# A change to a kernel

A Trainium2 kernel in raw Bass. Each change is traced through the code before it is run; then its result is given, and at the end why.

## The inputs

From the reference program:

~~~python
kernel_name = 'mk_seq_postln_d1_jaxref_r8_13f5da'
~~~

The reference program's inputs, by name, type and shape:

~~~text
L0_attn_hidden_states: float32 [2, 512, 512]
L0_attn_w_in: float32 [1284, 512]
L0_attn_conv_w: float32 [768, 4]
L0_attn_conv_b: float32 [768]
L0_attn_A_log: float32 [4]
L0_attn_D: float32 [4]
L0_attn_dt_bias: float32 [4]
L0_attn_w_out: float32 [512, 512]
L0_attn_ln1_w: float32 [512]
L0_attn_ln2_w: float32 [512]
L0_attn_gate_w: float32 [1792, 512]
L0_attn_up_w: float32 [1792, 512]
L0_attn_down_w: float32 [512, 1792]
L0_ffn_w_gate: float32 [8, 170, 64]
L0_ffn_w_up: float32 [8, 170, 64]
L0_ffn_w_down: float32 [8, 64, 170]
~~~

## The kernel

This version passes the check below. Parts that the changes do not touch are left out, as marked.

~~~python
from contextlib import ExitStack
import numpy as np
import concourse.bass as bass
from concourse import mybir
F32 = mybir.dt.float32
F32R = mybir.dt.float32r
BF16 = mybir.dt.bfloat16
ALU = mybir.AluOpType
ACT = mybir.ActivationFunctionType
P = 128
BATCH, SEQ, D = 2, 512, 512
TOK = BATCH * SEQ
TILES = TOK // P
CPB = SEQ // P
KT = D // P
HEADS = 4
CONV = 6
TAPS = 4
INTER = 1792
NJ = INTER // P
EPS = 1e-5
CARRIED = TILES - BATCH
OCT = 8
OD = D // OCT
OH = 170
OR = P // OCT
OM = -(-OH // OR)
# ... lines 28 to 33 stand in the diff
C_CB = C_CW + CONV * TAPS
C_ALOG = C_CB + CONV
C_D = C_ALOG + HEADS
C_DTB = C_D + HEADS
C_WDT = C_DTB + HEADS
C_END = C_WDT + KT * HEADS
# ... lines 40 to 52 left out
def build(nc, x_rows, params, ln_rows, w_stream, w_out, oct_raw, out):
    sign = octonion_signs()
    with ExitStack() as ctx:
# ... lines 56 to 59 left out
        xr = sb("xr", [P, TILES, D])
        AH = sb("AH", [P, KT, TOK], F32R)
        AL = sb("AL", [P, KT, TOK], F32R)
        ident = sb("ident", [P, P])
# ... lines 64 to 72 left out
        asum = sb("asum", [P, 3])
        gbuf = sb("gbuf", [P, 2, SEQ])
        late = ExitStack()
        wraw = sb("wraw", [P, 2, 2 * D], F32, late)
        WH = sb("WH", [P, 2, 2 * D], F32R, late)
        WL = sb("WL", [P, 2, 2 * D], F32R, late)
        mix = ExitStack()
        ZT = sb("ZT", [P, KT, TOK], F32, mix)
# ... lines 81 to 83 left out
        WOH = sb("WOH", [P, KT, D], F32R, mix)
        WOL = sb("WOL", [P, KT, D], F32R, mix)
        xn = sb("xn", [P, 2, D], F32, mix)
        pre = sb("pre", [P, 2, SEQ], F32, mix)
        junk = sb("junk", [P, D], F32, mix)
        wdtH = sb("wdtH", [P, KT, HEADS], F32R, mix)
        wdtL = sb("wdtL", [P, KT, HEADS], F32R, mix)
        U = sb("U", [P, P], F32, mix)
        ones = sb("ones", [P, P], F32, mix)
# ... lines 93 to 111 left out
        first = ExitStack()
        dtT = sb("dtT", [HEADS, TOK], F32, first)
        first.close()
        LT = sb("LT", [P, TILES, HEADS, P], F32, mix)
        EC = sb("EC", [P, CARRIED, HEADS, P], F32, mix)
# ... lines 117 to 123 left out
        S = sb("S", [P, HEADS, P], F32, mix)
# ... lines 125 to 130 left out
        FH = sb("FH", [P, OM, TOK], F32R)
        FL = sb("FL", [P, OM, TOK], F32R)
        GU = sb("GU", [P, 2, KT, OCT * OHP], F32R)
        DN = sb("DN", [P, OCT, OM, OD], F32R)
        ps = [ctx.enter_context(nc.psum_tensor(f"ps{n}", [P, D], F32)) for n in range(8)]
        gu_table = nc.dram_tensor("gu_table", (2, P, 4, 2, OHP), F32, kind="Internal").ap()
        dn_table = nc.dram_tensor("dn_table", (2, P, OM * OD), F32, kind="Internal").ap()
        x_in = [sem(f"x_in{n}") for n in range(4)]
        par_in, ln_in = sem("par_in"), [sem("ln_in1"), sem("ln_in2")]
        w_in = [sem(f"w_in{n}") for n in range(2)]
        wo_in = sem("wo_in")
        oct_in = sem("oct_in")
        table_out = sem("table_out")
        gu_in, dn_in = sem("gu_in"), sem("dn_in")
# ... lines 145 to 147 left out
        w_hi, w_lo = sem("w_hi"), sem("w_lo")
        wo_hi, wo_lo = sem("wo_hi"), sem("wo_lo")
        sq1, r1, xn1, tr1, hi1, lo1 = (sem(n) for n in ("sq1", "r1", "xn1", "tr1", "hi1", "lo1"))
        sq2, r2, xn2, tr2, hi2, lo2 = (sem(n) for n in ("sq2", "r2", "xn2", "tr2", "hi2", "lo2"))
        wdt_hi, wdt_lo = sem("wdt_hi"), sem("wdt_lo")
        proj, conv0, tap, conv_act, z_act = (sem(n) for n in ("proj", "conv0", "tap", "conv_act", "z_act"))
        dt_ps, sp_exp, sp = sem("dt_ps"), sem("sp_exp"), sem("sp")
        abs_sum, abs_ps, tern, th = sem("abs_sum"), sem("abs_ps"), sem("tern"), sem("th")
        dtT_ps, dtT_in = sem("dtT_ps"), sem("dtT_in")
        r_made, lt_ps, ec_ps, xb_ps, cb_ps = (sem(n) for n in ("r_made", "lt_ps", "ec_ps", "xb_ps", "cb_ps"))
        lt_exp, ec_exp, xb_rows, att, ends = (sem(n) for n in ("lt_exp", "ec_exp", "xb_rows", "att", "ends"))
# ... lines 159 to 164 left out
        x_new, tr3, hi3, lo3 = sem("x_new"), sem("tr3"), sem("hi3"), sem("lo3")
        fgate_ps, fup_ps, fgate_act, funit, f_hi, f_lo = (
            sem(n) for n in ("fgate_ps", "fup_ps", "fgate_act", "funit", "f_hi", "f_lo"))
# ... lines 168 to 171 left out
        def f(ap):
            return ap.bitcast(F32)
        def tile(n):
            return slice(n * P, (n + 1) * P)
        def half(n):
            return slice(n * SEQ, (n + 1) * SEQ)
# ... lines 178 to 181 left out
        IN_UNITS = IN_BLOCKS * 4
        CONV_UNITS = CONV * 2
        def in_unit(u):
            return u // 4, (u // 2) % 2, u % 2
        def n_states(c):
            return sum(1 for e in range(c) if e % CPB < CPB - 1)
        def n_carried(c):
            return sum(1 for e in range(c) if e % CPB)
        SP_ALL = 12 + SERIES
        def residual(pool, c):
            pool.wait_ge(h_rows, c + 1)
            pool.tensor_tensor(xr[:, c, :], xr[:, c, :], hrow[:, c % 2, :], ALU.add).then_inc(res1, 1)
# ... lines 194 to 197 left out
        def down_loads(jj, parity):
            first = 16 * w_loads(IN_BLOCKS + NJ + parity)
            return 8 * (jj - parity) + first
        def w_loads(n):
            return n // 2 + 1 + (1 if n >= IN_BLOCKS else 0)
        def wo_loads(e):
            return (IN_BLOCKS + e) // 2 + 1
        def wait_w_used(eng, n):
            if n < 0:
                return
            eng.wait_ge(proj, 4 * (n + 1))
        def hi_of(act, i, ready, done, bank):
            act.wait_ge(ready, i + 1)
            act.activation(AH[:, :, tile(i)], bank[:, :].rearrange("p (t q) -> p t q", t=KT), ACT.Copy
                           ).then_inc(done, 1)
        def lo_of(dve, i, hi, done, bank):
            dve.wait_ge(hi, i + 1)
            dve.tensor_tensor(AL[:, :, tile(i)], bank[:, :].rearrange("p (t q) -> p t q", t=KT),
                              f(AH[:, :, tile(i)]), ALU.subtract).then_inc(done, 1)
        block = ctx.enter_context(nc.Block())
        @block.sync
        def _(sync):
            def load_w(n):
                if n >= 2:
                    sync.wait_ge(w_lo, n - 1)
                sync.dma_start(wraw[:, n % 2, :], w_stream[n]).then_inc(w_in[n % 2], 16)
            def load_x(n):
                sync.dma_start(xr[:, 2 * n:2 * n + 2, :],
                               x_rows[2 * n * P:2 * (n + 1) * P, :].rearrange("(i p) d -> p i d", p=P)
# ... lines 227 to 234 stand in the diff
            load_w(1)
            sync.dma_start(oraw[:, :, :], oct_raw.rearrange("m p n -> p m n")).then_inc(oct_in, 16)
            sync.dma_start(ln_row[:, 1, :], ln_rows[:, 1, :]).then_inc(ln_in[1], 16)
            for n in range(2, IN_BLOCKS):
                load_w(n)
            sync.wait_ge(tern, 3)
            for s, t in enumerate((tpos, oraw)):
                for g in range(2):
                    sync.dma_start(gu_table[s, :, :, g, :], t[:, g, :].rearrange("p (j o) -> p j o", j=4)
                                   ).then_inc(table_out, 16)
                sync.dma_start(dn_table[s], t[:, 2, :]).then_inc(table_out, 16)
            for e in range(2):
                n = IN_BLOCKS + e
                sync.wait_ge(w_lo, n - 1)
                sync.dma_start(wraw[:, n % 2, :], w_out[e]).then_inc(w_in[n % 2], 16)
            for n in range(IN_BLOCKS, IN_BLOCKS + 2):
                sync.wait_ge(wo_lo, n - IN_BLOCKS + 1)
                sync.dma_start(wraw[:, n % 2, :], w_stream[n]
                               ).then_inc(w_in[n % 2], 16)
            sync.wait_ge(lo2, TILES)
            sync.wait_ge(res1, TILES)
            sync.wait_ge(table_out, 96)
            todo = [(i, k) for i in range(OCT) for k in range(OCT)]
            for n in range(IN_BLOCKS + 2, STREAM):
                load_w(n)
                for i, k in todo[:8]:
                    s, j = int(sign[i][k] < 0), i ^ k
                    sync.dma_start(f(GU[64 * (i % 2):64 * (i % 2) + 64, :, i // 2, OHP * k:OHP * (k + 1)]),
                                   gu_table[s, 64 * (j // 4):64 * (j // 4) + 64, j % 4]).then_inc(gu_in, 16)
# ... lines 264 to 268 left out
            for n in range(TILES):
                sync.wait_ge(y_rows, n + 1)
                sync.dma_start(out[tile(n), :], xr[:, n, :]).then_inc(y_out, 16)
            sync.wait_ge(y_out, 16 * TILES)
        @block.gpsimd
        def _(pool):
            pool.memset(ones[:, :], 1.0).then_inc(zeroed, 1)
            pool.memset(ident[:, :], 0.0).then_inc(zeroed, 1)
# ... lines 277 to 281 left out
            pool.affine_select(out=ident[:, :], in_=ident[:, :], compare_op=ALU.not_equal, fill=1.0,
# ... lines 283 to 287 left out
            pool.affine_select(out=U[:, :], in_=ones[:, :], compare_op=ALU.is_ge, fill=0.0,
                               base=0, pattern=[[1, P]], channel_multiplier=-1).then_inc(masks, 1)
            pool.affine_select(out=strict[:, :], in_=ones[:, :], compare_op=ALU.is_gt, fill=0.0,
                               base=0, pattern=[[-1, P]], channel_multiplier=1).then_inc(masks, 1)
            def split_w(n):
                pool.wait_ge(w_hi, n + 1)
                pool.tensor_tensor(WL[:, n % 2, :], wraw[:, n % 2, :], f(WH[:, n % 2, :]), ALU.subtract
                                   ).then_inc(w_lo, 1)
# ... lines 296 to 299 left out
                pool.wait_ge(eps_added[which], i + 1)
                pool.tensor_tensor(rstd[:, which, i:i + 1], rstd[:, which, i:i + 1], half_pow[:, 0:1], ALU.pow
                                   ).then_inc(r, 1)
            def rln_of(i, ve, re):
                pool.wait_ge(ve, i + 1)
# ... lines 305 to 312 stand in the diff
                    pool.wait_ge(lt_ps, c - 1)
                    pool.wait_ge(ec_ps, max(1, n_carried(c - 1)))
                pool.tensor_tensor(RH[:, c % 2], over_heads(U[:, :]), heads(f(aH[:, c, :])), ALU.mult
                                   ).then_inc(r_made, 1)
                pool.tensor_tensor(RL[:, c % 2], over_heads(U[:, :]), heads(f(aL[:, c, :])), ALU.mult
                                   ).then_inc(r_made, 1)
            def state_inputs(c):
                if c % CPB:
# ... lines 321 to 323 left out
                if c % CPB < CPB - 1:
                    pool.wait_ge(xb_rows, c + 1)
                    if c >= 2:
                        pool.wait_ge(s_ps, n_states(c - 1))
# ... lines 328 to 342 stand in the diff
                pool.tensor_tensor(WOL[:, 2 * e:2 * e + 2, :].rearrange("p t n -> p (t n)"),
                                   wraw[:, (IN_BLOCKS + e) % 2, :],
                                   f(WOH[:, 2 * e:2 * e + 2, :].rearrange("p t n -> p (t n)")), ALU.subtract
                                   ).then_inc(wo_lo, 1)
            pool.wait_ge(ends, 2)
            pool.wait_ge(table_out, 96)
            state_inputs(0)
            for k in range(TILES):
# ... lines 351 to 353 left out
                pool.tensor_tensor(AL[:, :, tile(k)], yg[:, k % 2], f(AH[:, :, tile(k)]), ALU.subtract
# ... lines 355 to 358 left out
                if k in (3, 4):
                    split_w(IN_BLOCKS + k - 3)
            rstd_of(1, TILES - 1, sq2, r2)
            residual(pool, TILES - 1)
            with pool.Fori(IN_BLOCKS + 2, STREAM - 1, 2) as n:
                for e in range(2):
                    pool.wait_ge(w_hi, n + e + 1)
                    slot = (IN_BLOCKS + e) % 2
                    pool.tensor_tensor(WL[:, slot, :], wraw[:, slot, :], f(WH[:, slot, :]), ALU.subtract
                                       ).then_inc(w_lo, 1)
            split_w(STREAM - 1)
            for i in range(TILES):
                rln_of(i, var_ready[0], rln_ready[0])
            for n in range(2 * OM):
                hf, m = divmod(n, OM)
                pool.wait_ge(f_hi, n + 1)
                pool.tensor_tensor(FL[:, m, half(hf)], gbuf[:, n % 2, :], f(FH[:, m, half(hf)]), ALU.subtract
                                   ).then_inc(f_lo, 1)
            for i in range(TILES):
                rln_of(i, var_ready[1], rln_ready[1])
        @block.scalar
        def _(act):
            def w_hi_of(n):
# ... lines 382 to 399 stand in the diff
                act.wait_ge(proj, u + 1)
                if u >= 2:
                    act.wait_ge(conv_act, u - 1)
                act.activation(pre[:, u % 2, :], ps[u % 6][:, :], ACT.Identity,
                               bias=par[:, C_CB + 2 * b + g:C_CB + 2 * b + g + 1],
                               scale=cw[:, 2 * b + g, TAPS - 1:TAPS]).then_inc(conv0, 1)
            def conv_silu(u):
                b, hf, g = in_unit(u)
                act.wait_ge(tap, (TAPS - 1) * (u + 1))
                act.activation(XBC[:, 2 * b + g, half(hf)], pre[:, u % 2, :], ACT.Silu).then_inc(conv_act, 1)
            act.wait_ge(par_in, 16)
            for u in range(CONV_UNITS):
                if u == 4:
                    w_hi_of(2)
                if u == 8:
                    w_hi_of(3)
                if u == 3:
                    for hf in range(BATCH):
                        act.wait_ge(dtT_ps, hf + 1)
                        act.activation(dtT[:, half(hf)], ps[6 + hf][0:HEADS, :], ACT.Copy).then_inc(dtT_in, 1)
                if u == 6:
                    act.wait_ge(sp, 2)
                    act.activation(sp_e[:, :, :], sp_s[:, :, :], ACT.Exp).then_inc(sp_exp, 1)
                    act.activation(negA[:, :], par[:, C_ALOG:C_ALOG + HEADS], ACT.Exp).then_inc(sp_exp, 1)
                if u == 9:
                    act.wait_ge(oct_in, 16)
                    for n in range(3):
                        if n:
                            act.wait_ge(abs_sum, n)
                        act.activation(tpos[:, 0, :], oraw[:, n, :], ACT.Abs,
                                       accum_out=asum[:, n:n + 1]).then_inc(abs_sum, 1)
# ... lines 431 to 433 left out
            conv_silu(CONV_UNITS - 1)
            def decays(c):
                act.wait_ge(lt_ps, c + 1)
                act.activation(LT[:, c].rearrange("p h q -> p (h q)"), ps[6][:, :], ACT.Exp).then_inc(lt_exp, 1)
                if c % CPB:
                    n = n_carried(c)
                    act.wait_ge(ec_ps, n + 1)
                    act.activation(EC[:, n].rearrange("p h q -> p (h q)"), ps[7][:, :], ACT.Exp
                                   ).then_inc(ec_exp, 1)
            def z_silu(u):
# ... lines 444 to 462 stand in the diff
                    act.wait_ge(y_ps, c - 1)
                    act.wait_ge(s_ps, n_states(c - 1))
                act.activation(XBr[:, c % 2].rearrange("p a q -> p (a q)"), ps[2][:, 0:2 * P], ACT.Copy
                               ).then_inc(xb_rows, 1)
            def norm2(i):
                act.wait_ge(h_rows, i + 1)
                if i:
                    act.wait_ge(sq2, i)
                else:
# ... lines 472 to 479 stand in the diff
                if k + 1 < TILES:
                    rows_xb(k + 1)
                act.wait_ge(y_gate, k + 1)
                if k == 0:
                    act.wait_ge(proj, IN_UNITS)
                act.activation(AH[:, :, tile(k)], yg[:, k % 2], ACT.Copy).then_inc(y_hi, 1)
                if k >= 1:
                    norm2(k - 1)
                if k in (1, 2):
                    w_hi_of(IN_BLOCKS + k - 1)
            hi_of(act, TILES - 3, tr2, hi2, ps[7])
            norm2(TILES - 1)
            hi_of(act, TILES - 2, tr2, hi2, ps[7])
            def gate(t, r):
# ... lines 494 to 497 left out
            def next_w_hi(t, e):
                slot = (IN_BLOCKS + e) % 2
                act.wait_ge(w_in[slot], 16 * (t + w_loads(IN_BLOCKS + 2 + e)))
                act.wait_ge(up_ps, 4 * t + 3 + e)
                act.activation(WH[:, slot, :], wraw[:, slot, :], ACT.Copy).then_inc(w_hi, 1)
            gate(0, 0)
            gate(0, 1)
            hi_of(act, TILES - 1, tr2, hi2, ps[7])
            gate(0, 2)
            next_w_hi(0, 0)
            gate(0, 3)
            next_w_hi(0, 1)
            with act.Fori(1, NJ // 2 - 1) as t:
                gate(t, 0)
                gate(t, 1)
                gate(t, 2)
                next_w_hi(t, 0)
                gate(t, 3)
                next_w_hi(t, 1)
            def first_h_hi(hf):
                for j in range(2):
                    act.activation(AH[:, j, half(hf)], hraw[:, j, half(hf)], ACT.Copy).then_inc(h_hi, 1)
            t = NJ // 2 - 1
            gate(t, 0)
            gate(t, 1)
            gate(t, 2)
# ... lines 524 to 526 left out
            gate(t, 3)
# ... lines 528 to 531 left out
            def h_hi_of(jj, e, parity):
                act.activation(AH[:, 2 * parity + e, :], hraw[:, 2 * jj + e, :], ACT.Copy).then_inc(h_hi, 1)
            for e in range(2):
                h_hi_of(1, e, 1)
            def down_inputs(jj, parity):
                slot = (IN_BLOCKS + NJ + parity) % 2
                act.wait_ge(down_used, jj - 1)
                act.wait_ge(w_in[slot], down_loads(jj, parity))
                act.activation(WH[:, slot, :], wraw[:, slot, :], ACT.Copy).then_inc(w_hi, 1)
                for e in range(2):
                    h_hi_of(jj, e, parity)
            with act.Fori(2, NJ // 2 - 1, 2) as jj:
# ... lines 544 to 550 stand in the diff
                act.wait_ge(funit, n + 1)
                act.activation(FH[:, m, half(hf)], gbuf[:, n % 2, :], ACT.Copy).then_inc(f_hi, 1)
            for n in range(2 * OM):
                act.wait_ge(fgate_ps, n + 1)
                if n >= 2:
                    act.wait_ge(f_lo, n - 1)
                act.activation(gbuf[:, n % 2, :], ps[2 * (n % 2)][:, :], ACT.Silu, scale=oscale[:, 0:1]
# ... lines 558 to 563 stand in the diff
            def three(out_ap, sH, sL, mH, mL, start, stop):
                pe.matmul(out_ap, sH, mH, start=start, stop=False)
                pe.matmul(out_ap, sH, mL, start=False, stop=False)
                return pe.matmul(out_ap, sL, mH, start=False, stop=stop)
            def turn(i, src, rows_ready, done, bank):
                pe.wait_ge(rows_ready, i + 1)
                for t in range(KT):
                    mm = pe.transpose(bank[:, tile(t)], src[:, tile(t)], ident[:, :])
                mm.then_inc(done, 1)
            def turn1(i):
# ... lines 574 to 585 stand in the diff
                    else:
                        pe.wait_ge(z_act, u - 5 - CONV_UNITS)
                for t in range(KT):
                    w = slice((g * KT + t) * P, (g * KT + t + 1) * P)
                    mm = three(ps[u % 6][:, :], WH[:, b % 2, w], WL[:, b % 2, w],
# ... lines 591 to 606 stand in the diff
                    mm = three(ps[6 + hf][0:HEADS, :], wdtH[:, t, :], wdtL[:, t, :],
                               AH[:, t, half(hf)], AL[:, t, half(hf)], t == 0, t == KT - 1)
                mm.then_inc(dtT_ps, 1)
            in_proj(4)
            pe.wait_ge(dtT_in, BATCH)
            for i in range(TILES):
                mm = pe.transpose(ps[6][:, HEADS * i:HEADS * (i + 1)], dtT[:, tile(i)],
                                  ident[0:HEADS, 0:HEADS])
            mm.then_inc(dt_ps, 1)
            def exponents(c):
                pe.wait_ge(r_made, 2 * (c + 1))
                if c:
                    pe.wait_ge(lt_exp, c)
                    if n_carried(c):
                        pe.wait_ge(ec_exp, n_carried(c))
                else:
                    pe.wait_ge(masks_r, 2)
                    pe.wait_ge(tern, 1)
                rH = RH[:, c % 2, :, :].rearrange("p h q -> p (h q)")
                rL = RL[:, c % 2, :, :].rearrange("p h q -> p (h q)")
                pe.matmul(ps[6][:, :], strictR[:, :], rH, start=True, stop=False)
                pe.matmul(ps[6][:, :], strictR[:, :], rL, start=False, stop=False)
                pe.matmul(ps[6][:, :].rearrange("p (h q) -> p h q", h=HEADS), identB[:, :],
                          over_heads(nmask[:, :]), start=False, stop=True).then_inc(lt_ps, 1)
# ... lines 631 to 643 stand in the diff
                    pe.wait_ge(att, c)
                else:
                    pe.wait_ge(z_act, 4)
                pe.transpose(ps[2][:, 0:P], XBC[:, 0, tile(c)], ident[:, :])
# ... lines 648 to 660 stand in the diff
                if carried:
                    n = n_carried(c)
                    pe.wait_ge(ce_made, n + 1)
                    pe.wait_ge(s_new, n_states(c))
                    for h in range(HEADS):
                        mm = pe.matmul(ps[4][:, tile(h)], S[:, h, :], EC[:, n, h, :], start=False,
                                       stop=h == HEADS - 1, skip_group_check=True)
                mm.then_inc(y_ps, 1)
                if c % CPB < CPB - 1:
# ... lines 670 to 674 left out
            def out_proj(i):
# ... lines 676 to 681 left out
                for t in range(KT):
                    mm = three(ps[6][:, :], AH[:, t, tile(i)], AL[:, t, tile(i)],
                               WOH[:, t, :], WOL[:, t, :], t == 0, t == KT - 1)
                mm.then_inc(o_ps, 1)
            def turn2(i):
                if i:
                    pe.wait_ge(lo2, i)
# ... lines 689 to 695 stand in the diff
                back(k)
                if k >= 1:
                    out_proj(k - 1)
                if k >= 2:
                    turn2(k - 2)
            def gate_up(t, r):
                if not is_first(t):
                    pe.wait_ge(unit, 4 * t + r - 3)
                if r < 2:
                    pe.wait_ge(w_lo, 2 * t + r + IN_BLOCKS + 1)
                hf, slot = r // 2, (IN_BLOCKS + r) % 2
                for g, done in enumerate((gate_ps, up_ps)):
                    for t_k in range(KT):
                        w = slice((g * KT + t_k) * P, (g * KT + t_k + 1) * P)
                        mm = three(ps[2 * r + g][:, :], WH[:, slot, w], WL[:, slot, w],
                                   AH[:, t_k, half(hf)], AL[:, t_k, half(hf)], t_k == 0, t_k == KT - 1)
                    mm.then_inc(done, 1)
            pe.wait_ge(lo2, CPB)
# ... lines 714 to 724 left out
            def down(jj, parity, e, i):
                slot, h, first, last = (IN_BLOCKS + NJ + parity) % 2, 2 * parity + e, jj == 0, jj == NJ // 2 - 1
                return three(ps[i][:, :], AH[:, h, tile(i)], AL[:, h, tile(i)],
                             WH[:, slot, e * D:(e + 1) * D], WL[:, slot, e * D:(e + 1) * D],
                             first and e == 0, last and e == 1)
            pe.wait_ge(w_lo, IN_BLOCKS + NJ + 1)
            for hf in range(2):
                pe.wait_ge(unit, 2 * NJ - 2 + 2 * hf)
                pe.wait_ge(h_lo, 2 * (hf + 1))
                for i in range(CPB * hf, CPB * (hf + 1)):
                    for e in range(2):
                        mm = down(0, 0, e, i)
            mm.then_inc(down_used, 1)
            with pe.Fori(1, NJ // 2 - 2, 2) as jj:
                for k in range(2):
                    pe.wait_ge(w_lo, jj + k + IN_BLOCKS + NJ + 1)
                    for e in range(2):
                        pe.wait_ge(h_lo, 2 * jj + 2 * k + e + 3)
# ... lines 743 to 748 stand in the diff
            for i in range(CPB):
                for e in range(2):
                    down(last - 1, 1, e, i)
            pe.wait_ge(w_lo, STREAM)
            pe.wait_ge(h_lo, NJ + 2)
            for i in range(TILES):
                if i >= CPB:
                    for e in range(2):
                        down(last - 1, 1, e, i)
# ... lines 758 to 786 stand in the diff
                    pe.wait_ge(f_lo, OM)
                if i == CPB:
                    pe.wait_ge(f_lo, 2 * OM)
                if i >= CPB:
                    pe.wait_ge(y_rows, i - CPB + 1)
                for m in range(OM):
                    pe.matmul(ps[4 + i % 4][:, :].rearrange("p (k d) -> p k d", k=OCT), FH[:, m, tile(i)],
                              DN[:, :, m, :], start=m == 0, stop=False)
                    mm = pe.matmul(ps[4 + i % 4][:, :].rearrange("p (k d) -> p k d", k=OCT), FL[:, m, tile(i)],
                                   DN[:, :, m, :], start=False, stop=m == OM - 1)
                mm.then_inc(facc_ps, 1)
        @block.vector
        def _(dve):
            def scaled_rows(i, rows, which, r, made):
                dve.wait_ge(r, i + 1)
                if which == 0 and i >= 2:
                    dve.wait_ge(tr1, i - 1)
                if which == 1 and i >= 2:
                    dve.wait_ge(tr2, i - 1)
# ... lines 806 to 816 stand in the diff
            dve.wait_ge(wdt_hi, 1)
            dve.tensor_tensor(wdtL[:, :, :], wdt, f(wdtH[:, :, :]), ALU.subtract).then_inc(wdt_lo, 1)
            dve.wait_ge(masks, 5)
            dve.tensor_copy(onesR[:, :], ones[:, :]).then_inc(masks_r, 1)
            dve.tensor_copy(strictR[:, :], strict[:, :]).then_inc(masks_r, 1)
            def conv_taps(u):
                b, hf, g = in_unit(u)
                dve.wait_ge(conv0, u + 1)
                for k in range(1, TAPS):
                    if k > 1:
                        dve.wait_ge(tap, (TAPS - 1) * u + k - 1)
                    o = pre[:, u % 2, k:SEQ]
                    dve.scalar_tensor_tensor(out=o, in0=ps[u % 6][:, 0:SEQ - k],
                                             scalar=cw[:, 2 * b + g, TAPS - 1 - k:TAPS - k], in1=o,
                                             op0=ALU.mult, op1=ALU.add).then_inc(tap, 1)
            done = [0]
            def step(ins):
                done[0] += 1
                ins.then_inc(sp, 1)
                dve.wait_ge(sp, done[0])
# ... lines 837 to 843 left out
            def softplus_rest():
# ... lines 845 to 862 left out
                step(dve.tensor_tensor(aL[:, :, :], a[:, :, :], f(aH[:, :, :]), ALU.subtract))
                assert done[0] == SP_ALL, done
            for u in range(CONV_UNITS):
# ... lines 866 to 870 left out
            dve.wait_ge(abs_ps, 1)
# ... lines 872 to 880 left out
            for n in range(3):
                dve.scalar_tensor_tensor(out=oraw[:, n, :], in0=oraw[:, n, :], scalar=oth[:, 1, n:n + 1],
                                         in1=tpos[:, n, :], op0=ALU.is_lt, op1=ALU.subtract).then_inc(th, 1)
# ... lines 884 to 899 left out
            def state(c):
                if c % CPB == CPB - 1:
                    return
                dve.wait_ge(s_ps, n_states(c) + 1)
                if c % CPB == 0:
# ... lines 905 to 912 left out
                                                   scalar=gdec[:, n_carried(c), h:h + 1],
                                                   in1=ps[5][:, tile(h)], op0=ALU.mult, op1=ALU.add)
                ins.then_inc(s_new, 1)
            def y_of(c):
# ... lines 917 to 922 stand in the diff
                                                   in1=ps[4][:, tile(h)], op0=ALU.mult, op1=ALU.add)
                ins.then_inc(y_skip, 1)
                dve.wait_ge(y_skip, c + 1)
                dve.tensor_tensor(yg[:, c % 2], yg[:, c % 2], ZT[:, :, tile(c)], ALU.mult).then_inc(y_gate, 1)
            def h_of(i):
                dve.wait_ge(o_ps, i + 1)
                if i >= 2:
                    dve.wait_ge(sq2, i - 1)
                    dve.wait_ge(xn2, i - 1)
                    dve.wait_ge(res1, i - 1)
# ... lines 933 to 939 stand in the diff
            attention(0)
            for k in range(TILES):
                if k + 1 < TILES:
                    attention(k + 1)
                if k >= 3:
                    lo_of(dve, k - 3, hi2, lo2, ps[7])
# ... lines 946 to 951 left out
            lo_of(dve, TILES - 3, hi2, lo2, ps[7])
            norm2(TILES - 2)
            h_of(TILES - 1)
            lo_of(dve, TILES - 2, hi2, lo2, ps[7])
            norm2(TILES - 1)
            def make_unit(t, r):
                j, hf = mlp_unit(t, r)
                dve.wait_ge(gate_act, 4 * t + r + 1)
                dve.wait_ge(up_ps, 4 * t + r + 1)
                dve.tensor_tensor(hraw[:, j, half(hf)], gbuf[:, r % 2, :], ps[2 * r + 1][:, :], ALU.mult
# ... lines 962 to 965 left out
            lo_of(dve, TILES - 1, hi2, lo2, ps[7])
# ... lines 967 to 975 left out
            def first_h_lo(hf):
                for j in range(2):
                    dve.wait_ge(h_hi, 2 * hf + j + 1)
                    dve.tensor_tensor(AL[:, j, half(hf)], hraw[:, j, half(hf)], f(AH[:, j, half(hf)]),
                                      ALU.subtract).then_inc(h_lo, 1)
            def h_lo_of(jj, e, parity):
                dve.wait_ge(h_hi, 2 * jj + e + 3)
                dve.tensor_tensor(AL[:, 2 * parity + e, :], hraw[:, 2 * jj + e, :],
                                  f(AH[:, 2 * parity + e, :]), ALU.subtract).then_inc(h_lo, 1)
# ... lines 985 to 1001 left out
            def moments(i, which):
                link(dve.bn_stats(bn[:, i % 2, :], xr[:, i, :]))
# ... lines 1004 to 1006 left out
            def normalize(i, which, done):
                dve.wait_ge(rln_ready[which], i + 1)
                dve.tensor_scalar(xr[:, i, :], xr[:, i, :], mv[:, i % 2, 0:1], rln[:, i % 2, 0:1],
                                  ALU.subtract, ALU.mult).then_inc(done, 1)
            for i in range(TILES):
                dve.wait_ge(acc_ps, i + 1)
                link(dve.tensor_tensor(xr[:, i, :], xr[:, i, :], ps[i][:, :], ALU.add))
# ... lines 1014 to 1030 stand in the diff
                                              in1=xr[:, i, :], op0=ALU.mult, op1=ALU.add))
                moments(i, 1)
                normalize(i, 1, y_rows)
def kernel(L0_attn_hidden_states, L0_attn_w_in, L0_attn_conv_w, L0_attn_conv_b, L0_attn_A_log, L0_attn_D,
           L0_attn_dt_bias, L0_attn_w_out, L0_attn_ln1_w, L0_attn_ln2_w, L0_attn_gate_w, L0_attn_up_w,
# ... lines 1036 to 1041 left out
    w_in, gate_w, up_w, down_w, w_out = (np.asarray(w) for w in (
        L0_attn_w_in, L0_attn_gate_w, L0_attn_up_w, L0_attn_down_w, L0_attn_w_out))
    def group(w, first):
        return w[first:first + P].reshape(P, KT, P).transpose(2, 1, 0)
# ... lines 1046 to 1048 left out
    blocks = [pair(group(w_in, m), group(w_in, n)) for m, n in order]
# ... lines 1050 to 1055 left out
    params = c(np.concatenate([
# ... lines 1057 to 1059 left out
        w_in[2 * D + 2 * P:].reshape(HEADS, KT, P).transpose(2, 1, 0).reshape(P, KT * HEADS),
# ... lines 1061 to 1069 left out
    down_like = padded(L0_ffn_w_down, 2).reshape(OCT, OD, OR, OM).transpose(0, 2, 3, 1).reshape(P, OM * OD)
# ... lines 1071 to 1080 left out
    return np.asarray(r.results[0]["out"]).reshape(BATCH, SEQ, D)
~~~

## The check

Each version is built for the chip and then run in the instruction-level simulator with its race detector on. The run must end, and the outputs must be finite and agree with the reference within bounds. A version can fail by a data race, a semaphore race, a deadlock, NaN or inf, wrong values, a read of memory that it has not written, or a refusal by the build. The simulator fills memory that was never written with NaN and refuses most reads of bytes that still belong to an earlier tile. The race detector takes semaphore waits and drains, with what follows from them, as order. Queue order serves between TensorE's matmuls and transposes, except in the row-tile case below; on another engine it does not order a compute instruction's write after an earlier compute instruction's read, whatever the distance. It also counts as data races, when nothing orders them, two engines on one PSUM bank and 32-partition quadrant, reads included; two matmuls from different row tiles of one tiling mode into one bank and quadrant; and two Pool instructions in which different Q7 cores both read or both write the same 16 partitions, the cores being counted from each operand's start partition. A wait on an engine's compute instruction covers its earlier compute instructions. Most reads of SBUF or PSUM bytes last written under another tensor's name are refused, padding included.

## Change 1, to the kernel above

~~~diff
--- before.py
+++ after.py
@@ -28,6 +28,7 @@
 OHP = OM * OR
 OCT_N = OCT * OH * OD
 IN_BLOCKS = 5
+WARM = 20
 STREAM = IN_BLOCKS + NJ + NJ // 2
 SERIES = 7
 C_CW = 0
@@ -227,8 +228,8 @@
                                ).then_inc(x_in[n], 16)
             load_x(0)
             sync.dma_start(ln_row[:, 0, :], ln_rows[:, 0, :]).then_inc(ln_in[0], 16)
+            load_w(0)
             load_x(1)
-            load_w(0)
             load_x(2)
             load_x(3)
             sync.dma_start(par[:, :], params).then_inc(par_in, 16)
@@ -305,8 +306,7 @@
                 pool.tensor_tensor(rln[:, i % 2, :], veps[:, i % 2, :], half_pow[:, 0:1], ALU.pow).then_inc(re, 1)
             for i in range(TILES):
                 rstd_of(0, i, sq1, r1)
-                if i == 2:
-                    split_w(0)
+            pool.wait_ge(w_lo, 1)
             split_w(1)
             def r_of(c):
                 if c >= 2:
@@ -328,15 +328,13 @@
                     pool.tensor_tensor(XW[:, c % 2], over_heads(XBr[:, c % 2, 0, :]), heads(wend[:, c, :]),
                                        ALU.mult).then_inc(xw_made, 1)
             split_w(2)
+            split_w(3)
             pool.wait_ge(sp, SP_ALL)
             pool.wait_ge(masks, 5)
             for c in range(2):
                 r_of(c)
-            split_w(3)
             split_w(4)
-            for c in range(2, CPB):
-                r_of(c)
-            for c in range(CPB, TILES):
+            for c in range(2, TILES):
                 r_of(c)
             for e in range(2):
                 pool.wait_ge(wo_hi, e + 1)
@@ -382,18 +380,21 @@
                 act.wait_ge(w_in[n % 2], 16 * w_loads(n))
                 wait_w_used(act, n - 2)
                 act.activation(WH[:, n % 2, :], wraw[:, n % 2, :], ACT.Copy).then_inc(w_hi, 1)
-            for i in range(TILES):
+            def mean_square1(i):
                 act.wait_ge(x_in[i // 2], 16)
                 if i >= 1:
                     act.wait_ge(sq1, i)
                 act.activation(junk[:, :], xr[:, i, :], ACT.Square, scale=float(D) ** -0.5,
                                accum_out=sumsq[:, 0, i:i + 1]).then_inc(sq1, 1)
-                if i == 1:
-                    w_hi_of(0)
-                if i >= 2:
-                    hi_of(act, i - 2, tr1, hi1, ps[6 + i % 2])
-            hi_of(act, TILES - 2, tr1, hi1, ps[6])
-            hi_of(act, TILES - 1, tr1, hi1, ps[7])
+            mean_square1(0)
+            mean_square1(1)
+            w_hi_of(0)
+            for i in range(0, TILES, 2):
+                hi_of(act, i, tr1, hi1, ps[6])
+                hi_of(act, i + 1, tr1, hi1, ps[7])
+                if i + 2 < TILES:
+                    mean_square1(i + 2)
+                    mean_square1(i + 3)
             w_hi_of(1)
             def conv_first(u):
                 b, hf, g = in_unit(u)
@@ -444,19 +445,6 @@
                 b, hf, g = in_unit(u)
                 act.wait_ge(proj, u + 1)
                 act.activation(ZT[:, 2 * (b - 3) + g, half(hf)], ps[u % 6][:, :], ACT.Silu).then_inc(z_act, 1)
-            act.wait_ge(sp, 1)
-            act.wait_ge(par_in, 16)
-            for b in range(BATCH):
-                if b == 0:
-                    w_hi_of(4)
-                for c in range(CPB * b, CPB * (b + 1)):
-                    decays(c)
-                for u in range(CONV_UNITS + CPB * b, CONV_UNITS + CPB * (b + 1)):
-                    z_silu(u)
-                e = b
-                act.wait_ge(w_in[(IN_BLOCKS + e) % 2], 16 * wo_loads(e))
-                act.activation(WOH[:, 2 * e:2 * e + 2, :].rearrange("p t n -> p (t n)"),
-                               wraw[:, (IN_BLOCKS + e) % 2, :], ACT.Copy).then_inc(wo_hi, 1)
             def rows_xb(c):
                 act.wait_ge(xb_ps, c + 1)
                 if c >= 2:
@@ -472,8 +460,22 @@
                     act.wait_ge(sq1, TILES)
                 act.activation(junk[:, :], hrow[:, i % 2, :], ACT.Square, scale=float(D) ** -0.5,
                                accum_out=sumsq[:, 1, i:i + 1]).then_inc(sq2, 1)
-            act.wait_ge(table_out, 96)
-            rows_xb(0)
+            def wo_hi_of(e):
+                act.wait_ge(w_in[(IN_BLOCKS + e) % 2], 16 * wo_loads(e))
+                act.activation(WOH[:, 2 * e:2 * e + 2, :].rearrange("p t n -> p (t n)"),
+                               wraw[:, (IN_BLOCKS + e) % 2, :], ACT.Copy).then_inc(wo_hi, 1)
+            act.wait_ge(sp, 1)
+            w_hi_of(4)
+            for c in range(TILES):
+                decays(c)
+            for u in range(CONV_UNITS, IN_UNITS):
+                z_silu(u)
+                if u == CONV_UNITS + 3:
+                    wo_hi_of(0)
+                if u == CONV_UNITS + 5:
+                    act.wait_ge(table_out, 96)
+                    wo_hi_of(1)
+                    rows_xb(0)
             for k in range(TILES):
                 if k >= 3:
                     hi_of(act, k - 3, tr2, hi2, ps[7])
@@ -544,7 +546,7 @@
                 for parity in range(2):
                     down_inputs(jj + parity, parity)
             down_inputs(NJ // 2 - 1, 0)
-            for i in range(TILES):
+            for i in range(CPB):
                 hi_of(act, i, tr3, hi3, ps[i])
             def ffn_hi(n):
                 hf, m = divmod(n, OM)
@@ -558,6 +560,8 @@
                                ).then_inc(fgate_act, 1)
                 if n:
                     ffn_hi(n - 1)
+                if 1 <= n <= CPB:
+                    hi_of(act, CPB + n - 1, tr3, hi3, ps[CPB + n - 1])
             ffn_hi(2 * OM - 1)
         @block.tensor
         def _(pe):
@@ -574,12 +578,19 @@
                 if i >= 2:
                     pe.wait_ge(lo1, i - 1)
                 turn(i, xn[:, i % 2, :], xn1, tr1, ps[6 + i % 2])
+            def in_first(hf, g, q):
+                pe.wait_ge(w_lo, 1)
+                pe.wait_ge(lo1, CPB * hf + 2 * (q + 1))
+                tokens = slice(hf * SEQ + q * 2 * P, hf * SEQ + (q + 1) * 2 * P)
+                for t in range(KT):
+                    w = slice((g * KT + t) * P, (g * KT + t + 1) * P)
+                    mm = three(ps[2 * hf + g][:, 2 * q * P:2 * (q + 1) * P], WH[:, 0, w], WL[:, 0, w],
+                               AH[:, t, tokens], AL[:, t, tokens], t == 0, t == KT - 1)
+                return mm
             def in_proj(u):
                 b, hf, g = in_unit(u)
                 if u % 4 == 0:
                     pe.wait_ge(w_lo, b + 1)
-                if b == 0:
-                    pe.wait_ge(lo1, CPB * (hf + 1))
                 if u >= 6:
                     if u - 6 < CONV_UNITS:
                         pe.wait_ge(tap, (TAPS - 1) * (u - 5))
@@ -591,16 +602,21 @@
                                AH[:, t, half(hf)], AL[:, t, half(hf)], t == 0, t == KT - 1)
                 mm.then_inc(proj, 1)
             pe.wait_ge(masks, 1)
-            for i in range(CPB):
-                turn1(i)
-            in_proj(0)
-            turn1(4)
-            turn1(5)
-            in_proj(1)
-            turn1(6)
-            turn1(7)
-            for u in range(2, 4):
-                in_proj(u)
+            for _ in range(WARM):
+                pe.transpose(ps[5][:, 0:P], ident[:, :], ident[:, :])
+            turn1(0)
+            turn1(1)
+            for hf in range(2):
+                for q in range(2):
+                    first = in_first(hf, 0, q)
+                    i = CPB * hf + 2 * q + 2
+                    if i < TILES:
+                        turn1(i)
+                        turn1(i + 1)
+                    second = in_first(hf, 1, q)
+                    if q:
+                        first.then_inc(proj, 1)
+                        second.then_inc(proj, 1)
             pe.wait_ge(wdt_lo, 1)
             for hf in range(BATCH):
                 for t in range(KT):
@@ -631,13 +647,6 @@
                 if c % CPB:
                     pe.matmul(ps[7][:, :], onesR[:, :], rH, start=True, stop=False)
                     pe.matmul(ps[7][:, :], onesR[:, :], rL, start=False, stop=True).then_inc(ec_ps, 1)
-            for u in range(5, IN_UNITS):
-                in_proj(u)
-                if u == CONV_UNITS - 1:
-                    pe.wait_ge(abs_sum, 3)
-                    pe.matmul(ps[7][:, 0:3], ones[:, :], asum[:, :], start=True, stop=True).then_inc(abs_ps, 1)
-                if u >= CONV_UNITS:
-                    exponents(u - CONV_UNITS)
             def front(c):
                 if c:
                     pe.wait_ge(xb_rows, c)
@@ -648,13 +657,23 @@
                 pe.transpose(ps[2][:, P:2 * P], XBC[:, 1, tile(c)], ident[:, :]).then_inc(xb_ps, 1)
                 pe.matmul(ps[3][:, :].rearrange("p (h q) -> p h q", h=HEADS), XBC[:, 1, tile(c)],
                           XBC[:, 2:CONV, tile(c)], start=True, stop=True).then_inc(cb_ps, 1)
+            for u in range(5, IN_UNITS):
+                in_proj(u)
+                if u == CONV_UNITS - 1:
+                    pe.wait_ge(abs_sum, 3)
+                    pe.matmul(ps[7][:, 0:3], ones[:, :], asum[:, :], start=True, stop=True).then_inc(abs_ps, 1)
+                if CONV_UNITS <= u < CONV_UNITS + CPB:
+                    exponents(2 * (u - CONV_UNITS))
+                    exponents(2 * (u - CONV_UNITS) + 1)
+                if u == IN_UNITS - 2:
+                    front(0)
             def back(c):
                 pe.wait_ge(att, c + 1)
                 pe.wait_ge(xb_rows, c + 1)
                 if c:
                     pe.wait_ge(y_skip, c)
                 else:
-                    pe.wait_ge(z_act, IN_UNITS - CONV_UNITS)
+                    pe.wait_ge(z_act, 6)
                 carried = c % CPB > 0
                 mm = pe.matmul(ps[4][:, :], XBr[:, c % 2, 0, :], LT[:, c].rearrange("p h q -> p (h q)"),
                                start=True, stop=not carried, skip_group_check=True)
@@ -689,7 +708,6 @@
                 else:
                     pe.wait_ge(ec_exp, CARRIED)
                 turn(i, xn[:, i % 2, :], xn2, tr2, ps[7])
-            front(0)
             for k in range(TILES):
                 if k + 1 < TILES:
                     front(k + 1)
@@ -743,6 +761,8 @@
                         for i in range(TILES):
                             mm = down(-1, 1 - k, e, i)
                     mm.then_inc(down_used, 1)
+            def turn3(i):
+                turn(i, xr[:, i, :], x_new, tr3, ps[i])
             last = NJ // 2 - 1
             pe.wait_ge(w_lo, STREAM - 1)
             pe.wait_ge(h_lo, NJ)
@@ -758,29 +778,37 @@
                 for e in range(2):
                     mm = down(last, 0, e, i)
                 mm.then_inc(acc_ps, 1)
-            def turn3(i):
-                turn(i, xr[:, i, :], x_new, tr3, ps[i])
-            for i in range(CPB):
-                turn3(i)
-            for n in range(2 * OM):
+                if i == 5:
+                    turn3(0)
+                    turn3(1)
+                if i == 6:
+                    turn3(2)
+            turn3(3)
+            def ffn(n, g, q=None):
                 hf, m = divmod(n, OM)
-                if n == 0:
-                    pe.wait_ge(gu_in, 16 * OCT * OCT)
-                    pe.wait_ge(lo3, CPB)
+                lo, hi = (0, SEQ) if q is None else (q * 2 * P, (q + 1) * 2 * P)
+                tokens = slice(hf * SEQ + lo, hf * SEQ + hi)
+                for t in range(KT):
+                    w = GU[:, g, t, m::OM]
+                    bank = ps[2 * (n % 2) + g][:, lo:hi]
+                    pe.matmul(bank, w, AH[:, t, tokens], start=t == 0, stop=False)
+                    mm = pe.matmul(bank, w, AL[:, t, tokens], start=False, stop=t == KT - 1)
+                return mm
+            pe.wait_ge(gu_in, 16 * OCT * OCT)
+            for q in range(2):
+                pe.wait_ge(lo3, 2 * (q + 1))
+                gate, up = ffn(0, 0, q), ffn(0, 1, q)
+            gate.then_inc(fgate_ps, 1)
+            up.then_inc(fup_ps, 1)
+            for n in range(1, 2 * OM):
                 if n == OM:
                     pe.wait_ge(lo3, TILES)
                 if n >= 2:
                     pe.wait_ge(funit, n - 1)
-                for g, done in enumerate((fgate_ps, fup_ps)):
-                    for t in range(KT):
-                        w = GU[:, g, t, m::OM]
-                        pe.matmul(ps[2 * (n % 2) + g][:, :], w, AH[:, t, half(hf)], start=t == 0, stop=False)
-                        mm = pe.matmul(ps[2 * (n % 2) + g][:, :], w, AL[:, t, half(hf)], start=False,
-                                       stop=t == KT - 1)
-                    mm.then_inc(done, 1)
-                if n < 2:
-                    turn3(CPB + 2 * n)
-                    turn3(CPB + 2 * n + 1)
+                ffn(n, 0).then_inc(fgate_ps, 1)
+                ffn(n, 1).then_inc(fup_ps, 1)
+                if n <= CPB:
+                    turn3(CPB + n - 1)
             pe.wait_ge(dn_in, 16 * OCT * OCT)
             for i in range(TILES):
                 if i == 0:
@@ -806,11 +834,14 @@
                 dve.scalar_tensor_tensor(out=xn[:, i % 2, :], in0=rows, scalar=rstd[:, which, i:i + 1],
                                          in1=ln_row[:, which, :], op0=ALU.mult, op1=ALU.mult).then_inc(made, 1)
             dve.wait_ge(ln_in[0], 16)
-            for i in range(TILES):
+            for i in range(0, TILES, 2):
                 scaled_rows(i, xr[:, i, :], 0, r1, xn1)
-                if i >= 1:
-                    lo_of(dve, i - 1, hi1, lo1, ps[6 + (i - 1) % 2])
-            lo_of(dve, TILES - 1, hi1, lo1, ps[7])
+                scaled_rows(i + 1, xr[:, i + 1, :], 0, r1, xn1)
+                if i == 0:
+                    dve.wait_ge(w_hi, 1)
+                    dve.tensor_tensor(WL[:, 0, :], wraw[:, 0, :], f(WH[:, 0, :]), ALU.subtract).then_inc(w_lo, 1)
+                lo_of(dve, i, hi1, lo1, ps[6])
+                lo_of(dve, i + 1, hi1, lo1, ps[7])
             dve.wait_ge(par_in, 16)
             wdt = par[:, C_WDT:C_END].rearrange("p (t h) -> p t h", t=KT)
             dve.tensor_copy(wdtH[:, :, :], wdt).then_inc(wdt_hi, 1)
@@ -917,6 +948,8 @@
                 dve.wait_ge(y_ps, c + 1)
                 if c >= 2:
                     dve.wait_ge(y_lo, c - 1)
+                if c == 0:
+                    dve.wait_ge(z_act, IN_UNITS - CONV_UNITS)
                 for h in range(HEADS):
                     ins = dve.scalar_tensor_tensor(out=yg[:, c % 2, h, :], in0=XBC[:, 0, tile(c)],
                                                    scalar=par[:, C_D + h:C_D + h + 1],
@@ -933,7 +966,6 @@
                 dve.tensor_tensor(hrow[:, i % 2, :], ps[6][:, :], xr[:, i, :], ALU.add).then_inc(h_rows, 1)
             dve.wait_ge(table_out, 96)
             dve.wait_ge(conv_act, CONV_UNITS)
-            dve.wait_ge(z_act, IN_UNITS - CONV_UNITS)
             dve.wait_ge(ln_in[1], 16)
             def norm2(i):
                 scaled_rows(i, hrow[:, i % 2, :], 1, r2, xn2)
@@ -1014,17 +1046,21 @@
                 moments(i, 0)
                 if i >= 1:
                     normalize(i - 1, 0, x_new)
-                if i >= 2:
-                    lo_of(dve, i - 2, hi3, lo3, ps[i - 2])
+                if i == CPB:
+                    lo_of(dve, 0, hi3, lo3, ps[0])
+                    lo_of(dve, 1, hi3, lo3, ps[1])
+                if i == CPB + 1:
+                    lo_of(dve, 2, hi3, lo3, ps[2])
+                    lo_of(dve, 3, hi3, lo3, ps[3])
             normalize(TILES - 1, 0, x_new)
-            lo_of(dve, TILES - 2, hi3, lo3, ps[TILES - 2])
-            lo_of(dve, TILES - 1, hi3, lo3, ps[TILES - 1])
             for n in range(2 * OM):
                 dve.wait_ge(fgate_act, n + 1)
                 dve.wait_ge(fup_ps, n + 1)
                 dve.scalar_tensor_tensor(out=gbuf[:, n % 2, :], in0=ps[2 * (n % 2) + 1][:, :],
                                          scalar=oscale[:, 1:2], in1=gbuf[:, n % 2, :],
                                          op0=ALU.mult, op1=ALU.mult).then_inc(funit, 1)
+                if 1 <= n <= CPB:
+                    lo_of(dve, CPB + n - 1, hi3, lo3, ps[CPB + n - 1])
             for i in range(TILES):
                 dve.wait_ge(facc_ps, i + 1)
                 link(dve.scalar_tensor_tensor(out=xr[:, i, :], in0=ps[4 + i % 4][:, :], scalar=oscale[:, 2:3],
~~~

### Trace

1. Hunks in order.
 - `WARM = 20`. Sync: `load_w(0)` goes before `load_x(1)`.
 - Pool: `split_w(0)` becomes `wait_ge(w_lo, 1)`; `split_w(3)` moves ahead of the `sp` wait; the r_of loops merge.
 - ACT: norm1 goes in pairs on ps[6]/ps[7]; all decays precede all z_silu; wo_hi_of and rows_xb(0) sit among the z units; half the hi3 work enters the FFN loop.
 - PE: warm transposes into ps[5]; block 0 in 256-token pieces (in_first); exponents two per unit; front(0) after unit 18; back(0) waits z_act 6; turn3 spread; ffn(0) in halves.
 - DVE: norm1 pairs plus WL slot 0; the z_act wait moves into y_of(0); lo3 moves.

2. w_lo now has two incrementing engines. Can one wait be met by either? DVE increments once after `wait_ge(w_hi, 1)`. Pool stays at `pool.wait_ge(w_lo, 1)` before split_w(1), so value 1 is always DVE's and 2 onward Pool's. Counts still match `w_lo, b + 1` and sync's `n - 1`. The operands wraw[0] and WH[0] come through ACT's w_in wait and w_hi. Pool's rewrite of WL[0] in split_w(2) waits w_hi 3, which ACT gives only after proj 4, so PE has finished slot 0.

3. Norm1 chain for deadlock. ACT: squares 0 and 1, w_hi 1, hi 0 (tr1 1), hi 1 (tr1 2), squares 2 and 3. DVE: rows 0 and 1, the WL split, lo 0, lo 1, then row 2 needing r1 3 and tr1 1. PE: turn1(0), turn1(1), in_first(0,0,0) needing w_lo 1 and lo1 2, turn1(2) needing lo1 1 and xn1 3. DVE's w_hi 1 precedes hi on ACT, so nothing circles. Pieces (0,·,1), (1,·,0), (1,·,1) need lo1 4, 6, 8, and the turns issued just before them are 2-3, 4-5, 6-7. At the last trip i = 8 and no turn is issued. ps[6]/ps[7] are rewritten only after lo1 ≥ i-1, that is, after both readers.

4. Does the second 256-column piece's start damage the first? The Trainium skill's PSUM page says first_mm clears the bits of the whole bank and no data. Piece q=0 ends with stop before q=1 starts in that bank, so its values stay. Banks are 2*hf+g = 0..3, the same as u % 6 for u=0..3. `first` at q=1 is the final gate matmul and `second` the final up matmul, so proj reaches 4 in unit order.

5. Warm transposes write ps[5][:,0:128] from ident after masks 1, the wait turn1 already needed. No engine reads ps[5] before in_proj(5) starts a new group there on the same queue. The dt matmuls write ps[6]/ps[7] after lo1 8, which the last in_first has waited for.

6. Middle chain. Pool split_w(3) needs w_hi 4, given at ACT's u==8 after proj 8; that needs no r_of. `sp` comes from DVE, which waits for ACT's `sp_exp`. Then r_of(0), r_of(1), and split_w(4) needing w_hi 5, which ACT gives before decays after proj 12. PE unit 12 needs w_lo 4, then exponents(0) needs r_made 2 and exponents(1) needs r_made 4 and lt_exp 1. r_of(2) needs lt_ps 1 and ec_ps 1, both from that pair. At unit 13 exponents(2) needs r_made 6, lt_exp 2, ec_exp 1. Unit 15 finishes exponents(7). Unit 16 needs w_lo 5, already obtainable.

7. Units 18 and 19 reuse ps[0], ps[1] and need z_act 1 and 2. ACT reaches z_silu(12) after decays(7), which needs only unit 15's exponents. wo_hi_of(0) needs w_in[1] at 48 (loads 1, 3 and w_out[0]); sync gets there after tern 3 and w_lo 4. wo_hi_of(1) needs 64 on w_in[0], after w_lo 5. rows_xb(0) needs xb_ps 1 from front(0), which follows unit 18 and needs z_act 4; that is earlier on ACT. No cycle.

8. Is front(0) safe on ps[2] and ps[3]? Units 14 and 15 were read there, z_act 3 and 4: covered. XBC is ACT's earlier work, covered by the same wait. back(0) writes ps[4] and ps[5], read by units 16 and 17, z_act 5 and 6: the new 6 is exact.

9. DVE dropped z_act 8 before attention. Could attention(0) then meet unfinished LT or EC? The attention body is left out. Its input from front(0) carries z_act 4, and on ACT every decay precedes z_silu(12), so any wait on cb_ps covers them. ZT is first read in y_of(0), after its own z_act 8. AH's overwrite on ACT still waits proj 20. The LT region over dtT is written after lt_ps, later in PE order than dtT's transposes.

10. Tail. PE issues turn3(0), turn3(1) after acc 6, turn3(2) after acc 7, turn3(3) after acc 8. DVE iteration 4 needs acc 5, has produced x_new 4, then waits hi3 1 and 2, which need only x_new 1 and 2 plus PE's down work: met. Iteration 5 needs tr3 3 and 4, needing x_new 3 and 4: met. ps[i] is overwritten after x_new i+1, after DVE's add has read it. On PE, AH tile i is read by down of that i, already issued before tr3; DVE's reads of it for h_lo are behind PE's wait for h_lo NJ + 2.

11. ffn(0) q=0 needs lo3 2, freeing ps[0], ps[1] and tokens 0..255; q=1 needs lo3 4, before ffn(1) takes ps[2], ps[3]. After n=1..4 PE issues turn3(4..7) into ps[4..7] with x_new 5..8. ACT hi at n needs tr3 4+n; DVE lo at n needs hi3 4+n. PE n=2 needs only funit 1, and n=11 needs lo3 8. Tiles 4..7 of AH/AL are disjoint from half 0's reads. facc on ps[4..7] follows lo3 8 on PE.

12. Does moving lo_of drop a DVE write-after-read guard on mv or bn? Iteration i starts with `link(...)`; its body is left out, but that instruction still stands between normalize(i-2) and moments(i) exactly as before. Pool's rln slot wait on var_ready comes from moments(i), after normalize(i-2). Neither rested on lo_of.

13. The forecast is a pass. The riskiest new access is front(0) writing ps[2]/ps[3] amid the z units, closed by `pe.wait_ge(z_act, 4)`; next is attention without z_act 8, covered through front(0), with its body unprinted.

Verdict before the run: it passes the check (chance of passing: 84 in 100).

### Result

The version passed the check.

## Why change 1 passed

A near version failed with a data race:

~~~text
PsumBankConflict: PSUM bank conflict (core 0): Activation READ(ps2) and the earlier PE WRITE(ps2) both use PSUM bank 2, partitions 0-31, and nothing orders them: the earlier instruction is PE instruction #414 and engine Activation is only synchronized with PE instructions through #399.
Prior Instruction I-1584 :  PE Matmult out=[dt.float32@ps2_set+128:[[512, 128], [1, 128]]] in=[dt.float32@ident_set:[[128, 128], [1, 128]], dt.float32@XBC_set+1024:[[6144, 128], [1, 128]]] start_tensor_calc=True stop_tensor_calc=True is_transpose=True tile_size=(128, 128) tile_position=(0, 0)  update:S[xb_ps]++1
[cut]
~~~

From that version to this one:

~~~diff
--- before.py
+++ after.py
@@ -471,8 +471,9 @@
             for u in range(CONV_UNITS, IN_UNITS):
                 z_silu(u)
-                if u in (CONV_UNITS + 3, CONV_UNITS + 5):
-                    wo_hi_of((u - CONV_UNITS) // 4)
+                if u == CONV_UNITS + 3:
+                    wo_hi_of(0)
                 if u == CONV_UNITS + 5:
                     act.wait_ge(table_out, 96)
+                    wo_hi_of(1)
                     rows_xb(0)
             for k in range(TILES):
@@ -708,5 +709,4 @@
                     pe.wait_ge(ec_exp, CARRIED)
                 turn(i, xn[:, i % 2, :], xn2, tr2, ps[7])
-            front(0)
             for k in range(TILES):
                 if k + 1 < TILES:
~~~

The easiest break was the moved `front(0)`: it must run once, after ps[2] and ps[3] are free. In the passing version its only call stands under `if u == IN_UNITS - 2:`. It waits `z_act` 4, so the reads of units 14 and 15 (14 % 6 = 2, 15 % 6 = 3) are done, and `rows_xb(0)` waits `xb_ps` 1.

The near version kept the old `front(0)` before the `k` loop as well. The second call's `z_act` 4 was already met and nothing made it wait for `rows_xb(0)`. The message names its second transpose: `ps2_set+128`, input `XBC_set+1024` (`XBC[:, 1, tile(0)]`), `update:S[xb_ps]++1`. From #399, the first call's last transpose, the code counts one `cb_ps` matmul, 12 of `in_proj(19)` and two transposes: #414. The ACT reader is likely `rows_xb(0)`; the message does not name its instruction. The rule comes from the message and the PSUM page: two engines on one bank and quadrant need order. Deleting the second call leaves one `xb_ps` count per tile, so `act.wait_ge(xb_ps, c + 1)` means tile c, and `pe.wait_ge(xb_rows, c)` orders each later `front(c)`.

The trace in hindsight. The forecast was right. Step 8 decided it, by `z_act` 3 and 4 for ps[2] and ps[3] and 6 for ps[5]; step 7 put `xb_ps` 1 before `rows_xb(0)`. Neither step, nor step 1, noted the removed second `front(0)`, the line the near run turns on, so the single increment of `xb_ps` went unchecked. Step 4 misnames two matmuls: block 0 holds conv units (u < `CONV_UNITS`), so `first` and `second` are its g = 0 and g = 1 pieces and not gate and up; the order it gives for `proj` holds. Step 9 rested on the left-out attention body and step 12 on the left-out body of `link` and the left-out lines of `moments`; the pass settles both for the simulator. A chip run of either version is not run.

To carry over. When a producer call is moved earlier on a queue, check that the old call is gone: a second call rewrites the bank after the reader's wait is met and puts the semaphore count one ahead.
